# A change to a kernel

A Trainium2 kernel in raw Bass for eight cores. Each change is traced through the code before it is run; then its result is given, and at the end why.

## The inputs

The reference program's inputs, by name, type and shape, before any split over the cores:

~~~text
L0_attn_x: float32 [8, 4096, 1024]
L0_attn_bv_q: float32 [16, 64]
L0_attn_bv_k: float32 [16, 64]
L0_attn_bv_v: float32 [16, 64]
L0_ffn_w_gate: int32 [3072, 1024]
L0_ffn_w_up: int32 [3072, 1024]
L0_ffn_w_down: int32 [1024, 3072]
L1_attn_W_qkv: float32 [1024, 3072]
L1_attn_b_qkv: float32 [3072]
L1_attn_ln_w: float32 [1024]
L1_attn_ln_b: float32 [1024]
L1_ffn_packed_weight: int32 [262144]
L1_ffn_weight_scale: float32 [1]
L1_ffn_bias: float32 [1024]
~~~

## The kernel

This version passes the check below. Parts that the changes do not touch are left out, as marked.

~~~python
import numpy as np
import concourse.bass as bass
import concourse.mybir as mybir
import concourse.bass_utils as bass_utils
from contextlib import ExitStack
F32 = mybir.dt.float32
BF16 = mybir.dt.bfloat16
I32 = mybir.dt.int32
AF = mybir.ActivationFunctionType
ALU = mybir.AluOpType
AX = mybir.AxisListType
T = 4096
D = 1024
NB = 8
NH = 24
EPS = 1e-5
NF = 3
BANKS = 7
LOADS = 60
L_WD, L_QK, L_V, L_WT = 24, 48, 52, 56
# ... lines 21 to 26 stand in the diff
WRING = 5
JOBS = 8
SW = (128, 256, 384, 384, 256, 128)
# ... lines 30 to 33 left out
def attention_visits(b):
    n = 4 * b + 4
    first = 8 * sum(4 * i + 4 for i in range(b))
    out = []
    width = lambda p: 1 - p / 4 if p < 4 else 1
    due = {}
# ... lines 40 to 43 left out
    def sums(group):
        items = [("av", b, first + 4 * j + k) for j in group for k in range(4)]
        if (group[-1] + 1) % (b + 1) == 0:
            items.append(("oe", b, group[-1] // (b + 1)))
        return items, 0.2 + 0.9 * len(group)
    for r in range(4 * n):
        c, p = divmod(2 * r, n)
        items, time = [], 0.0
        if r in due:
            items, time = sums(due[r])
        behind = 6 if b else 4
# ... lines 55 to 68 stand in the diff
            for _, scored, items in attention_visits(b) for item in items]
def norm_items(stage, b):
    a, f, t = "a" + stage, "b" + stage, "t" + stage
# ... lines 72 to 74 left out
def dense_items(b):
    out = []
    for h in range(NH):
# ... lines 78 to 86 left out
    for kind, i in (("a2", 2), ("a2", 3), ("b2", 2), ("b2", 3), ("t2", 2), ("t2", 3)):
        out.append((1.4, (kind, b, i)))
    out += [(1.8, ("q", b, o)) for o in range(8)]
    out.append((1.8, ("r", b, 0)))
# ... lines 91 to 94 left out
def last_items():
    b = LAST
    half = lambda g: ([("q", b, 8 * g + o) for o in range(8)] + [("r", b, g)])
# ... lines 98 to 104 stand in the diff
    norm = lambda i: [("a2", b, i), ("a2", b, i + 1), ("b2", b, i), ("b2", b, i + 1)]
    t2 = lambda i: [("t2", b, i), ("t2", b, i + 1)]
# ... lines 107 to 125 stand in the diff
def prep_items(b):
    out = [("xl", b, i) for i in range(4)] if b != 1 else []
    for kind, i in (("pa", 0), ("pa", 1), ("pb", 0), ("pa", 2), ("pb", 1), ("pt", 0), ("pa", 3),
                    ("pb", 2), ("pt", 1), ("pb", 3), ("pt", 2), ("pt", 3)):
        out.append((kind, b, i))
    return out + [("ks", b, 0)]
def merged(*streams):
    return [item for _, item in merged_at(*streams)]
def merged_at(*streams):
    out = []
    for s, (lo, hi, items) in enumerate(streams):
        total, done = sum(cost for cost, _ in items) or 1.0, 0.0
        for n, (cost, item) in enumerate(items):
# ... lines 139 to 141 left out
def tensor_time(kind, b, i):
    if kind in ("a1", "b1", "t1") or kind in ("a2", "b2", "t2") and i > 1:
        return 1.0
    if kind == "s":
        return 9 * (BANDS if b < LAST else HALVES)[i][2] / 2300
    if kind in ("q", "r") and b == LAST:
        return 0.9
    if kind == "ot":
        return 0.5
    return {"pt": 0.5, "t1": 0.5, "t2": 0.5, "t3": 0.5, "pr": 1.8, "pc": 4.0, "g": 1.8, "u": 1.8,
            "y": 1.8, "q": 1.8, "r": 1.8, "v": 1.8, "o": 0.65, "z": 1.8}.get(kind, 0.0)
def placed(rest, visits):
    total = sum(tensor_time(*item) for item in rest)
    after = list(zip(visits, visits[1:]))
    gaps = lambda pace: [max(0.0, pace * one[1] - two[0]) for one, two in after]
    low, high = 0.0, 1000.0
    for _ in range(60):
# ... lines 159 to 172 stand in the diff
    seq = prep_items(0)[:4] + [("fa", 0, 0)] + prep_items(0)[4:]
    seq += [("w0", 0, 0), ("rc", 0, 0)] + [("wx", 0, n) for n in range(6)]
    seq += merged((0.0, 1.0, attention_items(0)), (0.9, 1.7, product), (1.001, 1.5, norm_items("1", 0)),
                  (1.3, 1.75, spread(prep_items(1))))
    streams = [(1.03, 1.35, spread([("wx", 0, n) for n in range(6, 12)])),
               (1.12, 1.28, spread([("tu", 0, i) for i in range(2)])),
# ... lines 179 to 197 stand in the diff
        return [LOADS * b + i]
    if b == LAST and kind == "q" and i > 7:
        return [LOADS * NB + (i - 8) // 2]
    if b == LAST and kind in ("v", "z") and i % 4:
        first = LOADS * NB + (4 if i % 4 == 1 else 8) + 8 * (kind == "z") + 2 * (i // 4)
        return [first, first + 1]
    if kind == "q":
        return [LOADS * b + L_QK + i // 2]
    if kind == "y":
        return [LOADS * b + L_WD + i]
    if kind in ("v", "z"):
        first = {"v": L_V + 2 * (i // 4), "z": L_WT + 2 * (i // 4)}[kind]
        return [LOADS * b + first, LOADS * b + first + 1]
    return []
class Use:
    def __init__(self, bank, turn):
        self.bank, self.turn, self.number = bank, turn, None
class Load:
    def __init__(self, which):
        self.which, self.slot, self.before, self.turn, self.last = which, None, None, 0, None
# ... lines 218 to 225 left out
        last = 1 + n % 2 if n < L_WD else 0
# ... lines 227 to 229 left out
class Plan:
    def __init__(self):
# ... lines 232 to 239 left out
        self.use, self.job, self.load = {}, {}, {}
        place = {item: n for n, item in enumerate(base)}
        left, turns, held, n = [-1] * BANKS, [0] * BANKS, [], 0
        scored = max(place[item] for item in base if item[0] == "qk")
        self.slice = {}
        def take(item):
            banks = BANKS if item[1] == LAST and place[item[0:3]] > scored + 8 else NF
            bank = min((k for k in range(banks) if k not in held), key=lambda k: left[k])
            self.use[item] = Use(bank, turns[bank])
            left[bank], turns[bank] = place[item[0:3]], turns[bank] + 1
# ... lines 250 to 268 stand in the diff
                self.job[item] = len(self.job)
            for one in loads_of(*item):
                self.load.setdefault(one, Load(one)).last = item
        free = [None] * WRING
        turns = {}
        for one in self.load.values():
            one.slot = min(range(WRING), key=lambda s: -1 if free[s] is None else place[free[s].last])
            one.before, free[one.slot] = free[one.slot], one
            turns[one.slot, one.converts] = one.turn = turns.get((one.slot, one.converts), 0) + 1
# ... lines 278 to 288 stand in the diff
            kind = {"pa": "pb", "ap": "bp"}.get(kind, "b" + kind[1])
            assert place[kind, b, i] < place[jobs[n]]
        self.converted = {one.tile: one for one in self.load.values() if one.stores}
        todo = list(self.load.values())
        self.seq = []
        chunk, summed, stored, at = CHUNKS, -1, -1, -1
        for item in base:
            if item[0] == "w0":
                while todo[0].before is None:
# ... lines 298 to 315 left out
class Prog:
    def __init__(self, nc, es):
# ... lines 318 to 334 left out
        sb = lambda name, shape, dt: es.enter_context(nc.sbuf_tensor(name, shape, dt))
        self.con = {n: sb("c_" + n, [128, w], F32) for n, w in cols.items()}
        self.idf = sb("idf", [128, 128], F32)
        self.idb = sb("idb", [128, 128], BF16)
        self.tri2 = sb("tri2", [128, 2, 128], BF16)
        self.band = sb("band", [128, 384], BF16)
        self.half = sb("half", [128, 1], F32)
        self.b2 = [sb(f"b2{n}", [128, 8, 2], BF16) for n in "qk"]
        self.cq = sb("cq", [128, 8], F32)
# ... lines 344 to 351 stand in the diff
        assert CHUNKS == 8
        self.qh = [sb(f"qh{i}", [128, 512], BF16) for i in range(2)]
        self.at = [sb(f"at{i}", [128, 2, 512], BF16) for i in range(ATS)]
        self.aout = (self.x[2].bitcast(BF16).ap().rearrange("p i d -> p (i d)")
                     .rearrange("p (t n j) -> p t n j", t=8, n=8))
        self.of = [sb(f"of{i}", [128, 512], F32) for i in range(2)]
        self.xnt = [sb(f"xnt{i}", [128, D], BF16) for i in range(2)]
        self.xq = [sb(f"xq{i}", [128, D], BF16) for i in range(2)]
        self.fm = sb("fm", [128, 8, 512], BF16)
        self.fq = sb("fq", [128, 8, 512], BF16)
        self.sg = [sb(f"sg{i}", [128, 512], F32) for i in range(2)]
# ... lines 363 to 368 stand in the diff
        self.hk = self.h[:, 8192:12288].rearrange("p (c k) -> p c k", c=8)
        self.pki = self.fm.bitcast(I32).ap().rearrange("p c k -> p (c k)")
        self.tmp = self.xq[0].bitcast(I32)
        kl = self.kl.ap().rearrange("p c k -> p (c k)")
        self.unpacked = [kl[:, 0:2048], kl[:, 2048:4096]]
        self.vl = sb("vl", [128, 6, D], BF16)
        self.w = [sb(f"w{i}", [128, 2048], BF16) for i in range(WRING)]
        vl = self.vl.ap().rearrange("p t d -> p (t d)")
        klf = self.kl.ap().rearrange("p c k -> p (c k)")
# ... lines 378 to 386 left out
        self.cs = [sb(f"cs{i}", [128, 1], F32) for i in range(2)]
        self.inv = [sb(f"inv{i}", [128, 1], F32) for i in range(4)]
        ps = lambda name, shape, dt: es.enter_context(nc.psum_tensor(name, shape, dt))
        self.S = [ps(f"S{i}", [128, 2, 512], F32) for i in range(2)]
        self.O = ps("O", [128, 512], F32)
        self.F = [ps(f"F{i}", [128, 512], F32) for i in range(NF)]
        self.Fb = [f.bitcast(BF16)[:] for f in self.F]
        for S in self.S:
# ... lines 395 to 397 left out
        sem = lambda n: es.enter_context(nc.semaphore(n))
        self.ld, self.io, self.msk, self.sgn, self.scl = map(sem, "ld io msk sgn scl".split())
        self.ldr = sem("ldr")
        self.al, self.b2d, self.pcd, self.pce = map(sem, "al b2d pcd pce".split())
        self.ast = sem("ast")
        self.tun, self.tst = sem("tun"), [sem(f"tst{i}") for i in range(2)]
        self.xl = [sem(f"xl{i}") for i in range(4)]
        self.cl = [sem(f"cl{i}") for i in range(CHUNKS)]
        self.wl = [sem(f"wl{i}") for i in range(WRING)]
        self.wc = [sem(f"wc{i}") for i in range(WRING)]
# ... lines 408 to 414 stand in the diff
        self.qs, self.qk, self.sa, self.mk, self.av, self.oe = map(sem, "qs qk sa mk av oe".split())
        self.ls, self.lv, self.la, self.lp, self.vb, self.xb = map(sem, "ls lv la lp vb xb".split())
        self.kvt = sem("kvt")
        self.qb = sem("qb")
        self.sd, self.pl, self.zs, self.xd, self.ch, self.cn, self.pb = map(sem, "sd pl zs xd ch cn pb".split())
# ... lines 420 to 430 stand in the diff
        if b == LAST:
            return self.fq[:].rearrange("p c k -> p (c k)")[:, s0:s0 + n]
        return self.h[:, 6656 + s0:6656 + s0 + n]
    def centred(self, n):
# ... lines 435 to 441 stand in the diff
        e.wait_ge(sem, value)
def wait_free(e, G, u):
    wait(e, G.fr[u.bank], u.turn)
def wait_freed(e, G, item):
    u = G.plan.use[item]
    e.wait_ge(G.fr[u.bank], u.turn + 1)
def wait_filled(e, G, item):
    number = G.plan.slice[item] if item[0] == "y" else G.plan.use[item].number
    e.wait_ge(G.pf, number + 1)
def wait_weights(e, G, load):
    one = G.plan.load[load]
    e.wait_ge((G.wc if one.converts else G.wl)[one.slot], 16 * one.turn)
def wait_slot(e, G, one):
    if one.before is not None:
        wait_filled(e, G, one.before.last)
        if one.before.stores:
            e.wait_ge(G.wst[one.slot], 16 * one.before.stored)
def sync_program(G, e):
    P = G.plan
    back, names = set(), list(G.cin)
    for kind, b, i in P.seq:
        if kind == "xl":
            wait(e, G.ost, 64 * (b - 2))
# ... lines 465 to 476 left out
        elif kind == "ks" and b > 1:
            for n in range(4):
                wait_freed(e, G, ("pt", b, n))
            e.dma_start(out=G.kvd[:, b, :, 0:512].rearrange("c p k -> p c k"),
                        in_=G.keys(b)).then_inc(G.kvs, 16)
# ... lines 482 to 498 left out
        elif kind == "wl" and not P.load[i].converts:
# ... lines 500 to 512 left out
            elif one.n < L_WT:
                first = P.converted[one.tile]
                e.wait_ge(G.wst[first.slot], 16 * first.stored)
# ... lines 516 to 521 left out
        for load in loads_of(kind, b, i):
            one = P.load[load]
            if one.stores and load not in back:
                wait_weights(e, G, load)
                e.dma_start(out=G.wb[one.tile], in_=G.w[one.slot][:]).then_inc(G.wst[one.slot], 16)
                back.add(load)
    e.wait_ge(G.ost, 64 * NB)
def gpsimd_program(G, e):
    P = G.plan
    def rstd(item):
        J = P.job[item]
# ... lines 533 to 542 left out
    e.memset(G.half[:], -0.5).then_inc(G.io, 1)
    e.wait_ge(G.io, 2)
    for item in P.seq:
        kind, b, i = item
        if kind in NORMS:
# ... lines 548 to 554 left out
        elif kind == "b3":
            e.wait_ge(*((G.ch, 6 * (4 * b + i) + 1) if b < LAST else (G.cn, i + 1)))
            e.tensor_tensor(out=G.x[b % 3][:, i, :], in0=G.x[b % 3][:, i, :], in1=G.con["bias"][:],
                            op=ALU.add).then_inc(G.pb, 1)
# ... lines 559 to 569 left out
        elif kind == "ks" and b < 2:
            e.wait_ge(G.vb, 4 * b + 4)
            e.dma_start(out=G.kvd[:, b, :, 512:1024].rearrange("c p d -> p c d"),
                        in_=G.values(b).rearrange("p c i d -> p c (i d)")).then_inc(G.vst0, 16)
# ... lines 574 to 580 stand in the diff
            for name in list(G.cin)[G.ncols:]:
                e.dma_start(out=G.con[name][:], in_=G.cin[name][:]).then_inc(G.ldr, 16)
            e.dma_start(out=G.pki, in_=G.pk[:]).then_inc(G.ldr, 16)
def scalar_program(G, a):
    P = G.plan
    def attend(b, g):
        _, c, p = P.step[g]
        n = 512 - 128 * p if p < 4 else 512
        a.wait_ge(G.qk, g + 1)
        wait(a, G.av, g - ATS + 1)
        a.activation(out=G.at[g % ATS][:, :, 0:n], in_=G.S[g % 2][:, :, 0:n], func=AF.Sigmoid,
                     scale=0.5).then_inc(G.sa, 1)
# ... lines 593 to 596 left out
    for item in P.seq:
        kind, b, i = item
# ... lines 599 to 601 left out
        if kind == "b3" and b == LAST:
            J = P.job["a3", b, i]
            a.wait_ge(G.lv, J + 1)
            a.activation(out=G.centred(4 * b + i)[0], in_=G.x[b % 3][:, i, :], func=AF.Identity,
                         bias=G.mv[J % JOBS][:, 0:1], scale=-1.0).then_inc(G.cn, 1)
            continue
        if kind not in ("pr", "g", "q", "r", "o") and (kind != "t3" or b < LAST):
            continue
        u = P.use[item]
        F, freed = G.F[u.bank], G.fr[u.bank]
        a.wait_ge(G.pf, u.number + 1)
# ... lines 613 to 616 left out
        elif kind == "g":
            if i > 1 or b:
                wait_freed(a, G, ("u", b if i > 1 else b - 1, (i - 2) % NH))
            a.activation(out=G.sg[i % 2][:], in_=F[:], func=AF.Sigmoid,
                         scale=1.0 / 127.0).then_inc(G.sd, 1)
        elif kind == "q":
            if b == 0 and i == 0:
                a.wait_ge(G.pcd, 5)
            o, lo, n = (i, 0, 512) if b < LAST else (i % 8, i // 8 * 256, 256)
            if b == LAST and i == 0:
                wait_filled(a, G, ("y", b, 11))
            if b == LAST and i == 8:
                wait_filled(a, G, ("y", b, 23))
            a.activation(out=G.h[:, o * 512 + lo:o * 512 + lo + n], in_=F[:, 0:n], func=AF.Identity,
                         bias=G.cq[:, o:o + 1], scale=1.0 / 512.0).then_inc(freed, 1)
        elif kind == "t3":
            a.activation(out=G.fm[:, :, i * 128:(i + 1) * 128],
                         in_=G.Fb[u.bank][:, 0:1024].rearrange("p (c k) -> p c k", c=8), func=AF.Copy
# ... lines 635 to 646 stand in the diff
                         ).then_inc(freed, 1)
def tensor_program(G, t):
    P = G.plan
    def scores(b, g):
        _, c, p = P.step[g]
        if b and p % 4 == 0:
            t.wait_ge(G.cl[g // 4 % CHUNKS], 16 * (g // 4 // CHUNKS))
        if p == 0:
            t.wait_ge(G.qs, 8 * b + c + 1)
        wait(t, G.sa, g - 1)
        q0 = 128 * p if p < 4 else 0
        keys, Q = G.kv[g // 4 % CHUNKS] if b else G.fq[:, c, :], G.qh[c % 2]
        for h in (0, 1):
            r = slice(64 * h, 64 * h + 64)
            mm = t.matmul(G.S[g % 2][:, h, 0:512 - q0], keys[r, p % 4 * 128:p % 4 * 128 + 128],
                          Q[r, q0:512], start=True, stop=True)
        mm.then_inc(G.qk, 1)
    def sums(b, g):
        _, c, p = P.step[g]
        m = 8 * b + c
        t.wait_ge(G.sa, g + 1)
        if p < 4:
            t.wait_ge(G.mk, 4 * m + p + 1)
        if p == 0:
            wait(t, G.oe, m)
        q0 = 128 * p if p < 4 else 0
        values = G.kv[g // 4 % CHUNKS][:, 512 + p % 4 * 128:640 + p % 4 * 128] if b else (
            G.vst[:, c, p, :])
        for h in (0, 1):
            mm = t.matmul(G.O[64 * h:64 * h + 64, q0:512], values[:, 64 * h:64 * h + 64],
                          G.at[g % ATS][:, h, 0:512 - q0], start=p == 0, stop=p == 4 * b + 3,
                          tile_position=(0, 64 * h))
        mm.then_inc(G.av, 1)
    def turn_bf16(part, u):
        for c in range(8):
            mm = t.transpose(G.Fb[u.bank][:, c * 128:(c + 1) * 128], part(c), G.idb[:])
        mm.then_inc(G.pf, 1)
    def turn_f32(src, u):
        for i in range(4):
            mm = t.transpose(G.F[u.bank][:, i * 128:(i + 1) * 128], src[:, i * 128:(i + 1) * 128],
                             G.idf[:])
# ... lines 688 to 710 stand in the diff
            for j in range(4):
                h0 = (n % 6 * 4 + j) * 512 + i * 128
                mm = t.matmul(G.F[u.bank][:], G.h[:, h0:h0 + 128],
                              weights(load)[:, j * 512:j * 512 + 512],
                              start=n % 6 == 0 and j == 0, stop=n % 6 == 5 and j == 3)
            if k or n % 6 == 5:
                mm.then_inc(G.pf, 1)
    def turned(b, dc):
        k0 = 4 * b % 6 * 128
# ... lines 720 to 722 left out
    def product(n, u):
        it, jh = divmod(n, 2)
        for oc in range(8):
            wq, wk = G.wq_at[it // 2], G.wk_at[oc // 2]
            w0, k0 = (it % 2 * 8 + oc) * 128, oc % 2 * 1024 + jh * 512
            mm = t.matmul(G.F[u.bank][:], wq[:, w0:w0 + 128], wk[:, k0:k0 + 512], start=oc == 0,
                          stop=oc == 7)
        mm.then_inc(G.pf, 1)
    def bias_products(u):
        bq, bk = G.b2
        F = G.F[u.bank]
        for n in range(8):
            for oc in range(8):
                k0 = oc % 2 * 1024 + n * 128
                t.matmul(F[:, 2 * n:2 * n + 2], G.wk_at[oc // 2][:, k0:k0 + 128], bq[:, oc, :],
                         start=oc == 0, stop=oc == 7)
            for oc in range(8):
                w0 = (n % 2 * 8 + oc) * 128
                t.matmul(F[:, 16 + 2 * n:18 + 2 * n], G.wq_at[n // 2][:, w0:w0 + 128], bk[:, oc, :],
                         start=oc == 0, stop=oc == 7)
        for n in range(16):
# ... lines 744 to 756 stand in the diff
                mm = t.matmul(G.F[u.bank][0:1, lo:hi], G.wtk[:, dc:dc + 1], keys, start=dc == 0 and lo == 0,
                              stop=dc == 7 and hi == (512 if half is None else 256))
        mm.then_inc(G.pf, 1)
    def band_scores(b, i, u):
        j, q0, width = (BANDS if b < LAST else HALVES)[i]
        k0 = (4 * b - 2 + j) % 6 * 128
        for dc in range(8):
            mm = t.matmul(G.F[u.bank][:, 0:width], G.kl[:, dc, k0:k0 + 128],
                          G.h[:, dc * 512 + q0:dc * 512 + q0 + width], start=dc == 0, stop=False)
        mm = t.matmul(G.F[u.bank][:, 0:width], G.ones[:], G.srow[:, q0:q0 + width], start=False,
                      stop=True)
        mm.then_inc(G.pf, 1)
    def band_sums(b, i, half, u):
        tiles = G.banded(b, i)
        for n, (j, s0) in enumerate(tiles):
            mm = t.matmul(G.F[u.bank][:], G.masked(b, s0, 128),
# ... lines 773 to 792 stand in the diff
            turn_bf16(lambda c: G.values(b)[:, c, i, :], u)
        elif kind in ("t1", "t2"):
            k = 8 * b + 4 * (kind == "t2") + i
# ... lines 796 to 798 left out
        elif kind == "t3":
            t.wait_ge(G.qb, 4 * b + i + 1)
            wait_free(t, G, u)
            turn_bf16(lambda c: G.xq[i % 2][:, c * 128:(c + 1) * 128], u)
        elif kind == "ot":
            t.wait_ge(G.oe, 8 * b + i + 1)
# ... lines 805 to 816 stand in the diff
            wait_free(t, G, u)
            product(i, u)
# ... lines 819 to 821 left out
            bias_products(u)
        elif kind == "r":
# ... lines 824 to 839 stand in the diff
            wait_freed(t, G, ("r", b, half))
            wait_free(t, G, u)
            band_scores(b, i, u)
        elif kind == "o":
            if b < LAST:
# ... lines 845 to 847 left out
                wait_freed(t, G, ("v", b, 4 + i // 2))
                wait_freed(t, G, ("s", b, (2, 3, 6, 7)[i // 2]))
# ... lines 850 to 859 stand in the diff
    def statistics(item, row):
        J = P.job[item]
# ... lines 862 to 869 left out
    def normalise(item, out, row, done):
        J = P.job[item]
# ... lines 872 to 878 stand in the diff
        z, zi = G.centred(n)
        v.wait_ge(G.lp, J + 1)
        c0 = 6 * n if b < LAST else 24 * LAST + 5 * i - 1
        if b < LAST:
            v.tensor_scalar(out=z, in0=G.x[b % 3][:, i, :], scalar1=mean, scalar2=None,
                            op0=ALU.subtract).then_inc(G.ch, 1)
            v.wait_ge(G.ch, c0 + 1)
        else:
            v.wait_ge(G.cn, i + 1)
        v.reduce_max(out=mx[:], in_=z, axis=AX.X, apply_absolute_value=True).then_inc(G.ch, 1)
        v.wait_ge(G.ch, c0 + 2)
        v.tensor_scalar(out=am[:], in0=mx[:], scalar1=rs, scalar2=1e-5, op0=ALU.mult,
                        op1=ALU.max).then_inc(G.ch, 1)
        v.wait_ge(G.ch, c0 + 3)
        v.reciprocal(out=ri[:], in_=am[:]).then_inc(G.ch, 1)
        v.tensor_scalar(out=G.inv[n % 4][:], in0=am[:], scalar1=con["wsc"][:], scalar2=1.0 / 127.0,
                        op0=ALU.mult, op1=ALU.mult)
# ... lines 896 to 901 stand in the diff
        v.wait_ge(G.ch, c0 + 6)
        if n > 1:
            wait_filled(v, G, ("t3", (n - 2) // 4, (n - 2) % 4))
        v.tensor_scalar(out=G.xq[n % 2][:], in0=zi, scalar1=127.0, scalar2=None,
                        op0=ALU.min).then_inc(G.qb, 1)
    def wait_filled_tile(k):
        if k > 1:
            v.wait_ge(G.pf, P.t_use(k - 2) + 1)
    def unpack(n):
        half, g = divmod(n, 2)
        out = G.unpacked[n % 2].rearrange("p (c s r) -> p c s r", c=4, s=2)
        wait(v, G.tst[n % 2], 16 * (n // 2))
        if n == 0:
            G.values_stored(v, 1)
        for k in range(4):
            s, c = divmod(k, 2)
            pk = G.pki[:, 1024 * g + 512 * c:1024 * g + 512 * c + 512]
            wait(v, G.tun, 8 * n + 2 * k)
# ... lines 920 to 926 left out
    for out, val, op in ((G.idf[:], 0.0, ALU.is_equal), (G.idb[:], 0.0, ALU.is_equal),
                         (G.tri2[:, 0, :], 0.0, ALU.is_ge), (G.tri2[:, 1, :], 0.0, ALU.is_ge)):
        v.tensor_scalar(out=out, in0=G.iot[:, 0:128], scalar1=val, scalar2=None,
                        op0=op).then_inc(G.msk, 1)
    v.tensor_scalar(out=G.band[:, 0:256], in0=G.iot[:, 0:256], scalar1=0.0, scalar2=None,
# ... lines 932 to 939 stand in the diff
        if kind == "pa":
            v.wait_ge(*((G.x1l[i], 16) if b == 1 else (G.xl[i], 16 * max(b, 1))))
# ... lines 942 to 951 left out
        elif kind == "qs":
# ... lines 953 to 966 left out
            elif i == 0:
                for n in range(4):
                    wait_freed(v, G, ("pt", 0, n))
            if 8 * b + i > 1:
                v.wait_ge(G.qk, P.unit_end[8 * b + i - 2] + 1)
            v.tensor_scalar(out=G.qh[i % 2][:], in0=G.kv[g // 4 % CHUNKS][:, 0:512] if b else G.fq[:, i, :],
                            scalar1=con["bvq"][:, i:i + 1], scalar2=None,
                            op0=ALU.mult).then_inc(G.qs, 1)
        elif kind == "qk":
            if P.step[i][2] < 4:
                at = G.at[i % ATS][:, :, 0:128]
                v.wait_ge(G.sa, i + 1)
                v.tensor_tensor(out=at, in0=at, in1=G.tri2[:], op=ALU.mult).then_inc(G.mk, 1)
        elif kind == "oe":
            m = 8 * b + i
            v.wait_ge(G.av, P.unit_end[m] + 1)
            if m > 1:
                wait_filled(v, G, ("ot", (m - 2) // 8, (m - 2) % 8))
            v.tensor_scalar(out=G.of[i % 2][:], in0=G.O[:], scalar1=con["bvv"][:, i:i + 1],
                            scalar2=None, op0=ALU.mult).then_inc(G.oe, 1)
        elif kind == "a1":
            wait_freed(v, G, ("ot", b, 7))
# ... lines 989 to 992 left out
        elif kind in ("b1", "b2"):
# ... lines 994 to 1000 left out
        elif kind == "bp":
            n, J = 4 * b + i, P.job["ap", b, i]
            z = G.centred(n)[0]
# ... lines 1004 to 1009 left out
                                   op0=ALU.mult, op1=ALU.add).then_inc(G.xd, 1)
        elif kind == "a3":
# ... lines 1012 to 1018 stand in the diff
                part = x[:, 2 * (i // 12) + k, i // 6 % 2 * 512:i // 6 % 2 * 512 + 512]
                v.wait_ge(G.pf, u.number + 1)
                v.scalar_tensor_tensor(out=part, in0=G.F[u.bank][:], scalar=1.0 / 127.0, in1=part,
                                       op0=ALU.mult, op1=ALU.add).then_inc(G.fr[u.bank], 1)
        if kind not in USES_BANK or kind in ("pr", "q", "r", "o") or kind == "t3" and b == LAST:
            continue
        u = P.use[item]
# ... lines 1026 to 1034 stand in the diff
            fm, k0 = G.fq if kind == "t1" else G.fm, i * 128
            if kind == "t2":
                fm, k0 = G.kl, (4 * b + i) % 6 * 128
# ... lines 1038 to 1045 stand in the diff
            one = lambda n: F[:, n:n + 16].rearrange("p (c k) -> p c k", k=2)
            v.tensor_copy(out=G.cq[:], in_=one(0)[:, :, 0]).then_inc(G.pcd, 1)
            v.tensor_copy(out=G.wtf[:], in_=one(16)[:, :, 0]).then_inc(G.pcd, 1)
            v.tensor_copy(out=G.bb[:], in_=F[0:1, 32:34]).then_inc(G.pcd, 1)
# ... lines 1050 to 1052 left out
            v.scalar_tensor_tensor(out=G.bb[:, 1:2], in0=G.bb[:, 0:1], scalar=1.0, in1=G.bb[:, 1:2],
# ... lines 1054 to 1061 left out
        elif kind == "ot":
            part = x[:, :, i * 128:(i + 1) * 128]
            v.tensor_tensor(out=part, in0=part, in1=F[:].rearrange("p (i d) -> p i d", i=4),
                            op=ALU.add).then_inc(freed, 1)
        elif kind == "g":
            v.wait_ge(G.sd, NH * b + i + 1)
# ... lines 1068 to 1075 left out
        elif kind == "v":
            half = i // 4
# ... lines 1078 to 1080 left out
        elif kind == "s":
# ... lines 1082 to 1084 left out
            v.tensor_tensor(out=G.masked(b, SO[j] + beyond, width), in0=F[:, 0:width],
                            in1=G.band[:, m0:m0 + width], op=ALU.mult).then_inc(freed, 1)
        elif kind == "z":
            n, half = 4 * b + i % 4, i // 4
            part = x[:, i % 4, half * 512:half * 512 + 512]
            v.wait_ge(G.pb, n + 1)
            v.scalar_tensor_tensor(out=part, in0=F[:], scalar=G.inv[n % 4][:], in1=part,
                                   op0=ALU.mult, op1=ALU.add).then_inc(freed, 1)
# ... lines 1093 to 1099 stand in the diff
                block.sync(lambda e: sync_program(G, e))
                block.gpsimd(lambda e: gpsimd_program(G, e))
                block.scalar(lambda a: scalar_program(G, a))
                block.tensor(lambda t: tensor_program(G, t))
                block.vector(lambda v: vector_program(G, v))
        _NC.append(nc)
    return _NC[0]
def _stage_consts(inputs):
    f32 = np.float32
    g = lambda k: np.asarray(inputs[k])
    rows = lambda a: np.ascontiguousarray(np.broadcast_to(a.astype(f32).reshape(1, -1), (128, a.size)))
# ... lines 1111 to 1143 left out
~~~

## The check

Each version is built for the chip and then run in the instruction-level simulator with its race detector on. The run must end, and the outputs must be finite and agree with the reference within bounds. A version can fail by a data race, a semaphore race, a deadlock, NaN or inf, wrong values, a read of memory that it has not written, or a refusal by the build. The simulator fills memory that was never written with NaN and refuses most reads of bytes that still belong to an earlier tile.

## Change 1, to the kernel above

~~~diff
--- before.py
+++ after.py
@@ -21,6 +21,7 @@
 TILES = 44
 LAST = NB - 1
 LEAD = 0.06
+AHEAD = (0.06,)*8
 CHUNKS = 8
 ATS = 6
 GROUP = 1
@@ -55,14 +56,17 @@
         if 2 * r > behind and (2 * r - behind) % n == 0:
             items.append(("ot", b, (2 * r - behind) // n - 1))
             time += 0.5
-        if r == 0:
+        if r == 0 and b < 2:
             items.append(("qs", b, 0))
-        if p == n - 2 and c < 7:
-            items.append(("qs", b, c + 1))
+        if p == n - 2 and (c < 7 or 0 < b < LAST):
+            items.append(("qs", b, c + 1) if c < 7 else ("qs", b + 1, 0))
         g = first + 2 * r
         both = width(p) + width(p + 1)
-        out.append((time + 0.1 + 0.23 * both, both, items + [("qk", b, g), ("qk", b, g + 1)]))
-    last = sums(due[4 * n + 1])[0] + [("ot", b, 7)]
+        items += [("qk", b, g), ("qk", b, g + 1)]
+        if r == 0 and b > 1:
+            items.append(("ot", b - 1, 7))
+        out.append((time + 0.1 + 0.23 * both, 0.4 + 0.8 * both, items))
+    last = sums(due[4 * n + 1])[0] + ([("ot", b, 7)] if b in (0, LAST) else [])
     return out + [(0.0, 0.0, [("ot", b, 6)] + last if n == 4 else last)]
 def attention_items(b):
     return [(scored / 2, item) if item[0] == "qk" else (0.0, item)
@@ -98,7 +102,7 @@
     v = lambda i: [("v", b, i), ("v", b, 4 + i)]
     values = lambda g: [("v", b, 4 * h + 2 * g + k) for h in (0, 1) for k in (0, 1)]
     sums = lambda i: [("o", b, 2 * i), ("o", b, 2 * i + 1), ("ap", b, i)]
-    chain = lambda i: [("bp", b, i), ("a3", b, i), ("b3", b, i)]
+    chain = lambda i: [("bp", b, i), ("a3", b, i), ("b3", b, i), ("c3", b, i)]
     turn = lambda i: [("t3", b, i)]
     rows = lambda i: [("z", b, i), ("z", b, 4 + i), ("st", b, i)]
     y = lambda lo, hi: [("y", b, n) for n in range(lo, hi)]
@@ -107,19 +111,27 @@
     s = lambda *js: [("s", b, j) for j in js]
     return (y(0, 13) + norm(0) + y(13, 16) + t2(0) + half(0) + s(0, 1, 2) + v(0) + sums(0)
             + y(16, 20) + chain(0) + y(20, 24) + norm(2) + v(1) + s(3) + sums(1) + turn(0) + rows(0) + t2(2) + half(1) + chain(1)
-            + s(4, 5, 6) + v(2) + sums(2) + turn(1) + s(7) + v(3) + sums(3) + [("bp", b, 2)] + rows(1) + [("a3", b, 2), ("bp", b, 3), ("b3", b, 2), ("a3", b, 3)]
-            + turn(2) + [("b3", b, 3)] + rows(2) + turn(3) + rows(3))
+            + s(4, 5, 6) + v(2) + sums(2) + turn(1) + s(7) + v(3) + sums(3) + [("bp", b, 2)] + rows(1) + [("a3", b, 2), ("bp", b, 3), ("b3", b, 2), ("c3", b, 2), ("a3", b, 3)]
+            + turn(2) + [("b3", b, 3), ("c3", b, 3)] + rows(2) + turn(3) + rows(3))
 def late_items(b):
     out = []
-    for s in range(7):
+    for s in range(8):
+        if s < 4:
+            out += [(1.0, ("o", b, 2 * s)), (1.0, ("o", b, 2 * s + 1))]
         if 2 <= s < 6:
-            out.append((2.0, ("b3", b, s - 2)))
+            out.append((1.5, ("b3", b, s - 2)))
+        if 3 <= s < 7:
+            out.append((1.0, ("t3", b, s - 3)))
+        if 1 <= s < 5:
+            out.append((1.5, ("bp", b, s - 1)))
+        if 2 <= s < 6:
+            out.append((1.0, ("c3", b, s - 2)))
+        if 1 <= s < 5:
+            out.append((1.5, ("a3", b, s - 1)))
         if s < 4:
-            out += [(1.0, ("o", b, 2 * s)), (1.0, ("o", b, 2 * s + 1)), (1.0, ("ap", b, s))]
-        if 1 <= s < 5:
-            out += [(1.5, ("bp", b, s - 1)), (1.5, ("a3", b, s - 1))]
-        if s >= 3:
-            out += [(1.0, ("t3", b, s - 3)), (1.0, ("z", b, s - 3))]
+            out.append((1.0, ("ap", b, s)))
+        if 3 <= s < 7:
+            out.append((1.0, ("z", b, s - 3)))
     for i in range(4):
         out += [(1.0, ("z", b, 4 + i)), (0.0, ("st", b, i))]
     return out
@@ -159,14 +171,23 @@
         pace = (low + high) / 2
         low, high = (pace, high) if sum(gaps(pace)) < total else (low, pace)
     out, due, time = [], 0.0, 0.0
-    rest = list(rest)
+    rest = [(item, tensor_time(*item)) for item in rest]
     for (_, _, items), gap in zip(visits, gaps(pace) + [0.0]):
-        while rest and time + tensor_time(*rest[0]) / 2 < due:
-            time += tensor_time(*rest[0])
-            out.append(rest.pop(0))
+        while rest:
+            item, cost = rest[0]
+            whole = item[0] not in SPLIT or cost < tensor_time(*item)
+            if time + cost * (0.5 if whole else 0.75) < due:
+                time += cost
+                out.append(rest.pop(0)[0])
+            elif not whole and time + cost / 4 < due:
+                time += cost / 2
+                out.append(("h" + item[0], *item[1:]))
+                rest[0] = (item, cost / 2)
+            else:
+                break
         out += items
         due += gap
-    return out + rest
+    return out + [item for item, _ in rest]
 def order():
     spread = lambda items: [(1.0, i) for i in items]
     product = [(1.8, ("pr", 0, n)) for n in range(16)] + [(4.0, ("pc", 0, 0))]
@@ -179,19 +200,22 @@
                (1.46, 1.54, spread([("tu", 0, i) for i in range(2, 4)]))]
     for b in range(NB):
         if b > 1:
-            streams.append((b - 0.5, b - 0.15 - LEAD, spread(prep_items(b))))
+            start = b - AHEAD[b - 1]
+            streams.append((start - 0.45, start - 0.12, spread(prep_items(b))))
         if b:
             streams.append((b + 1 - LEAD + 0.002, b + 1.002, norm_items("1", b)))
         streams.append((b + 1, b + 2 if b < LAST else b + 1.57, dense_items(b)))
         streams.append((b + 2, b + (2.36 if b < LAST - 1 else 2.5), late_items(b) if b < LAST else spread(last_items())))
     rest = merged_at(*streams)
     for b in range(1, NB):
-        lo = 1.12 if b == 1 else b - LEAD
-        part = [item for at, item in rest if lo <= at < b + 1 - LEAD]
-        seq += [item for at, item in rest if (b - LEAD if b > 1 else 0.0) <= at < lo]
+        lo, hi = 1.12 if b == 1 else b - AHEAD[b - 1], b + 1 - AHEAD[b]
+        part = [item for at, item in rest if lo <= at < hi]
+        seq += [item for at, item in rest if at < lo] if b == 1 else []
         seq += placed(part, attention_visits(b))
-    return seq + [item for at, item in rest if at >= NB - LEAD]
+    return seq + [item for at, item in rest if at >= hi]
 USES_BANK = ("pt", "ot", "pr", "pc", "t1", "g", "u", "t2", "q", "r", "v", "s", "o", "t3", "z")
+SPLIT = ("g", "u", "y", "q", "v", "z")
+HALF = tuple("h" + kind for kind in SPLIT)
 NORMS = ("pa", "a1", "a2", "ap", "a3")
 def loads_of(kind, b, i):
     if kind in ("g", "u"):
@@ -250,19 +274,28 @@
             return bank
         for item in base:
             kind, b, i = item
+            if kind in HALF and kind != "hy":
+                assert not held
+                take((kind[1:], b, i))
             if kind in USES_BANK:
-                take(item)
+                if item not in self.use:
+                    take(item)
                 self.use[item].number = n
                 n += 1
-            if kind == "y" and i % 6 == 0:
+            if kind in ("y", "hy") and i % 6 == 0 and not held:
                 held = [take(("y", b, i, 0))]
                 held.append(take(("y", b, i, 1)))
+            if kind == "hy" and i % 6 == 5:
+                self.use["y", b, i - 5, 0].number, n = n, n + 1
             if kind == "y":
                 if i % 6 == 5:
+                    first, second = (self.use["y", b, i - 5, k] for k in (0, 1))
+                    if first.number is None:
+                        first.number, n = n, n + 1
+                    second.number = n
                     for k in (0, 1):
-                        self.use["y", b, i - 5, k].number = n + k
                         left[held[k]] = place[item]
-                    held, n = [], n + 1
+                    held = []
                 self.slice[item] = n
                 n += 1
             if item[0] in NORMS:
@@ -278,11 +311,11 @@
             if one.stores:
                 turns[one.slot] = one.stored = turns.get(one.slot, 0) + 1
         for b in range(NB - 1):
-            assert place["o", b, 7] < place["u", b + 1, 13] and place["b3", b, 3] < place["u", b + 1, 16]
+            assert all(place["c3", b, k] < place["u", b + 1, 4 * u] for k, u in enumerate((2, 4, 5)))
+            assert b > NB - 4 or place["ks", b + 2, 0] < place["o", b, 6] < place["c3", b, 3] < place["pt", b + 3, 0]
+            assert place["o", b, 7] < place["u", b + 1, 13]
             assert place["v", b, 7] < place["t3", b, 0] < place["z", b, 7] < place["t2", b + 1, 0]
             assert place["u", b, NH - 1] < place["t1", b + 1, 0]
-            assert b == 0 or place["u", b - 1, NH - 1] < place["pt", b + 1, 0]
-            assert b == 0 or place["ks", b + 1, 0] < place["t1", b, 0]
         jobs = list(self.job)
         for n in range(JOBS, len(jobs)):
             kind, b, i = jobs[n - JOBS]
@@ -344,8 +377,8 @@
         self.wtk = sb("wtk", [128, 8], BF16)
         self.wtf = sb("wtf", [128, 8], F32)
         self.bb = sb("bb", [1, 2], F32)
-        self.srow = sb("srow", [1, 512], BF16)
-        self.ones = sb("ones", [1, 128], BF16)
+        self.srow = sb("srow", [128, 512], BF16)
+        self.ones = sb("ones", [128, 128], BF16)
         self.x = [sb(f"x{i}", [128, 4, D], F32) for i in range(3)]
         self.vst = sb("vst", [128, 8, 4, 128], BF16)
         self.kv = [sb(f"kv{i}", [128, 1024], BF16) for i in range(CHUNKS)]
@@ -363,6 +396,7 @@
         self.h = sb("h", [128, NH * 512], BF16)
         self.hf, self.hi = self.h.bitcast(F32), self.h.bitcast(I32)
         self.iot = self.sg[0]
+        self.kst = sb("kst", [128, 8, 512], BF16)
         self.kl = sb("kl", [128, 8, 6 * 128], BF16)
         klf = self.kl.ap().rearrange("p c k -> p (c k)")
         self.vkl = klf[:, 0:4096].rearrange("p (c i d) -> p c i d", c=8, i=4)
@@ -408,7 +442,7 @@
         self.wst = [sem(f"wst{i}") for i in range(WRING)]
         self.wx = [sem(f"wx{i}") for i in range(12)]
         self.x1l = [sem(f"x1l{i}") for i in range(4)]
-        self.kst, self.vst0 = sem("kst"), sem("vst0")
+        self.kss, self.vst0 = sem("kss"), sem("vst0")
         self.kvs, self.ost = sem("kvs"), sem("ost")
         self.pf = sem("pf")
         self.fr = [sem(f"fr{i}") for i in range(BANKS)]
@@ -420,11 +454,11 @@
     def values(self, b):
         return self.vkl if b == 1 else self.vst[:]
     def keys_stored(self, e, b):
-        e.wait_ge(*((self.kst, 16 * (b + 1)) if b < 2 else (self.kvs, 16 * (b - 1))))
+        e.wait_ge(*((self.kss, 16 * (b + 1)) if b < 2 else (self.kvs, 16 * (b - 1))))
     def values_stored(self, e, b):
         e.wait_ge(*((self.vst0, 16 * (b + 1)) if b < 2 else (self.kvt, 16 * (b - 1))))
     def keys(self, b):
-        return self.hk if b == 1 else self.fq[:]
+        return self.hk if b == 1 else self.kst[:] if b else self.fq[:]
     def banded(self, b, i):
         return [(j, SO[j] + 128 * (i - max(j - 2, 0))) for j in (i, i + 1, i + 2) if b or j > 1]
     def masked(self, b, s0, n):
@@ -435,7 +469,10 @@
         if n // 4 == LAST:
             row = self.x[(LAST + 1) % 3]
             return row[:, n % 4, :], row.bitcast(I32)[:, n % 4, :]
-        z0 = 4096 + n % 2 * 1024
+        if n % 4 == 3:
+            kst = self.kst[:].rearrange("p c k -> p (c k)")
+            return kst.bitcast(F32)[:, 0:1024], kst.bitcast(I32)[:, 0:1024]
+        z0 = (2048, 4096, 5120)[n % 4]
         return self.hf[:, z0:z0 + 1024], self.hi[:, z0:z0 + 1024]
 def wait(e, sem, value):
     if value > 0:
@@ -574,7 +611,7 @@
             for n in range(4):
                 wait_freed(e, G, ("pt", b, n))
             e.dma_start(out=G.kvd[:, b, :, 0:512].rearrange("c p k -> p c k"),
-                        in_=G.keys(b)).then_inc(G.kst, 16)
+                        in_=G.keys(b)).then_inc(G.kss, 16)
         elif kind == "wx":
             e.dma_start(out=G.wb[L_WD + i], in_=G.wd[i]).then_inc(G.wx[i], 16)
         elif kind == "rc":
@@ -635,12 +672,14 @@
                          ).then_inc(freed, 1)
         elif kind == "r":
             lo, n = (0, 512) if b < LAST else (256 * i, 256)
-            a.activation(out=G.srow[:, lo:lo + n], in_=F[0:1, 0:n], func=AF.Identity, bias=G.bb[:, 1:2],
+            a.activation(out=G.srow[0:1, lo:lo + n], in_=F[0:1, 0:n], func=AF.Identity, bias=G.bb[:, 1:2],
                          scale=1.0 / 512.0).then_inc(freed, 1)
         elif kind == "o":
             n, z0 = 4 * b + i // 2, i % 2 * 512
             if b < LAST:
-                wait(a, G.qb, n - 1)
+                wait(a, G.qb, 4 * b)
+                if i == 6:
+                    G.keys_stored(a, b + 2 if b < LAST - 1 else LAST)
             elif i == 0:
                 a.wait_ge(G.ost, 64 * LAST)
             a.activation(out=G.centred(n)[0][:, z0:z0 + 512], in_=F[:], func=AF.Copy
@@ -688,23 +727,25 @@
         mm.then_inc(G.pf, 1)
     def weights(load):
         return G.w[P.load[load].slot]
-    def features(load, w0, u):
-        for dc in range(8):
+    def features(load, w0, u, part):
+        for dc in part:
             mm = t.matmul(G.F[u.bank][:], weights(load)[:, w0 + dc * 128:w0 + dc * 128 + 128],
                           G.fq[:, dc, :], start=dc == 0, stop=dc == 7)
-        mm.then_inc(G.pf, 1)
-    def token_rows(tile, loads, u):
-        for dc in range(8):
+        if dc == 7:
+            mm.then_inc(G.pf, 1)
+    def token_rows(tile, loads, u, part):
+        for dc in part:
             if dc % 4 == 0:
                 wait_weights(t, G, loads[dc // 4])
             mm = t.matmul(G.F[u.bank][:], tile(dc),
                           weights(loads[dc // 4])[:, dc % 4 * 512:dc % 4 * 512 + 512],
                           start=dc == 0, stop=dc == 7)
-        mm.then_inc(G.pf, 1)
-    def down(b, n):
+        if dc == 7:
+            mm.then_inc(G.pf, 1)
+    def down(b, n, part):
         load = LOADS * b + L_WD + n
         wait_weights(t, G, load)
-        for k in (0, 1):
+        for k in [p // 4 for p in part[::4]]:
             u, i = P.use["y", b, n - n % 6, k], 2 * (n // 12) + k
             if n % 6 == 0:
                 wait_free(t, G, u)
@@ -744,13 +785,14 @@
             mm = t.matmul(F[0:1, 32:34], bq[:, n // 2, n % 2:n % 2 + 1], bk[:, n // 2, :],
                           start=n == 0, stop=n == 15)
         mm.then_inc(G.pf, 1)
-    def scored(b, load, half, w0, u):
-        for dc in range(8):
+    def scored(b, load, half, w0, u, part):
+        for dc in part:
             for keys, lo, hi in turned(b, dc) if half is None else ((turned(b, dc)[half][0], 0, 256),):
                 mm = t.matmul(G.F[u.bank][:, lo:hi], weights(load)[:, w0 + dc * 128:w0 + dc * 128 + 128],
                               keys, start=dc == 0 and lo == 0, stop=dc == 7 and hi == (512 if half is None
                                                                                        else 256))
-        mm.then_inc(G.pf, 1)
+        if dc == 7:
+            mm.then_inc(G.pf, 1)
     def row(b, half, u):
         for dc in range(8):
             for keys, lo, hi in turned(b, dc) if half is None else ((turned(b, dc)[half][0], 0, 256),):
@@ -773,20 +815,26 @@
                           G.vl[:, (4 * b - 2 + j) % 6, half * 512:half * 512 + 512], start=n == 0,
                           stop=n == len(tiles) - 1)
         mm.then_inc(G.pf, 1)
-    t.wait_ge(G.msk, 7)
+    t.wait_ge(G.msk, 9)
+    begun = None
     for item in P.seq:
         kind, b, i = item
+        part = range(8)
+        if kind in HALF:
+            kind, part, begun = kind[1:], range(4), (kind[1:], b, i)
+        elif item == begun:
+            part, begun = range(4, 8), None
         if kind == "qk":
             scores(b, i)
         elif kind == "av":
             sums(b, i)
         elif kind == "y":
-            if i == 0:
-                wait_freed(t, G, ("u", b, NH - 1))
-            down(b, i)
+            if i < 6 and part[0] == 0:
+                wait_freed(t, G, ("u", b, 4 * i + 3))
+            down(b, i, part)
         if kind not in USES_BANK:
             continue
-        u, loads = P.use[item], loads_of(*item)
+        u, loads = P.use[kind, b, i], loads_of(kind, b, i)
         if kind == "pt":
             t.wait_ge(G.vb, 4 * b + i + 1)
             wait_free(t, G, u)
@@ -805,12 +853,13 @@
             wait_free(t, G, u)
             turn_f32(G.of[i % 2], u)
         elif kind in ("g", "u"):
-            if kind == "g" and i == 0:
-                for n in range(4):
-                    wait_freed(t, G, ("t1", b, n))
-            wait_weights(t, G, loads[0])
-            wait_free(t, G, u)
-            features(loads[0], 1024 * (kind == "u"), u)
+            if part[0] == 0:
+                if kind == "g" and i == 0:
+                    for n in range(4):
+                        wait_freed(t, G, ("t1", b, n))
+                wait_weights(t, G, loads[0])
+                wait_free(t, G, u)
+            features(loads[0], 1024 * (kind == "u"), u, part)
         elif kind == "pr":
             if i == 0:
                 t.wait_ge(G.al, 128)
@@ -824,16 +873,18 @@
             wait_free(t, G, u)
             row(b, i if b == LAST else None, u)
         elif kind == "q":
-            if i % 8 == 0:
-                for n in range(4) if b < LAST else (i // 4, i // 4 + 1):
-                    wait_freed(t, G, ("t2", b, n))
-            wait_weights(t, G, loads[0])
-            wait_free(t, G, u)
-            scored(b, loads[0], i // 8 if b == LAST else None, 1024 * (i % 2), u)
+            if part[0] == 0:
+                if i % 8 == 0:
+                    for n in range(4) if b < LAST else (i // 4, i // 4 + 1):
+                        wait_freed(t, G, ("t2", b, n))
+                wait_weights(t, G, loads[0])
+                wait_free(t, G, u)
+            scored(b, loads[0], i // 8 if b == LAST else None, 1024 * (i % 2), u, part)
         elif kind == "v":
-            wait_free(t, G, u)
+            if part[0] == 0:
+                wait_free(t, G, u)
             k0 = (4 * b + i % 4) % 6 * 128
-            token_rows(lambda dc: G.kl[:, dc, k0:k0 + 128], loads, u)
+            token_rows(lambda dc: G.kl[:, dc, k0:k0 + 128], loads, u, part)
         elif kind == "s":
             half = i // 4 if b == LAST else 0
             wait_freed(t, G, ("q", b, 8 * half + 7))
@@ -850,10 +901,11 @@
             wait_free(t, G, u)
             band_sums(b, i // 2, i % 2, u)
         elif kind == "z":
-            wait_freed(t, G, ("t3", b, i % 4))
-            wait_free(t, G, u)
+            if part[0] == 0:
+                wait_freed(t, G, ("t3", b, i % 4))
+                wait_free(t, G, u)
             k0 = i % 4 * 128
-            token_rows(lambda dc: G.fm[:, dc, k0:k0 + 128], loads, u)
+            token_rows(lambda dc: G.fm[:, dc, k0:k0 + 128], loads, u, part)
 def vector_program(G, v):
     P = G.plan
     con = G.con
@@ -872,7 +924,7 @@
         v.wait_ge(G.lp, J + 1)
         v.tensor_scalar(out=out, in0=row, scalar1=G.mv[J % JOBS][:, 0:1], scalar2=G.rs[J % JOBS][:],
                         op0=ALU.subtract, op1=ALU.mult).then_inc(done, 1)
-    def quantise(b, i):
+    def scale(b, i):
         n, J = 4 * b + i, P.job["a3", b, i]
         mean, rs = G.mv[J % JOBS][:, 0:1], G.rs[J % JOBS][:]
         mx, am, ri, cs = G.mx[n % 2], G.am[n % 2], G.ri[n % 2], G.cs[n % 2]
@@ -896,6 +948,11 @@
         v.wait_ge(G.ch, c0 + 4)
         v.tensor_scalar(out=cs[:], in0=ri[:], scalar1=rs, scalar2=127.0 if b < LAST else -127.0,
                         op0=ALU.mult, op1=ALU.mult).then_inc(G.ch, 1)
+    def clip(b, i):
+        n = 4 * b + i
+        c0 = 6 * n if b < LAST else 24 * LAST + 5 * i - 1
+        cs = G.cs[n % 2]
+        z, zi = G.centred(n)
         v.wait_ge(G.ch, c0 + 5)
         v.tensor_scalar(out=zi, in0=z, scalar1=cs[:], scalar2=-128.0, op0=ALU.mult,
                         op1=ALU.max).then_inc(G.ch, 1)
@@ -932,8 +989,11 @@
                     op0=ALU.is_ge).then_inc(G.msk, 1)
     v.tensor_scalar(out=G.band[:, 256:384], in0=G.iot[:, 0:128], scalar1=-1.0, scalar2=None,
                     op0=ALU.is_le).then_inc(G.msk, 1)
-    v.memset(G.ones[:], 1.0).then_inc(G.msk, 1)
-    v.wait_ge(G.msk, 7)
+    v.memset(G.ones[:], 0.0).then_inc(G.msk, 1)
+    v.memset(G.srow[:], 0.0).then_inc(G.msk, 1)
+    v.wait_ge(G.msk, 8)
+    v.memset(G.ones[0:1, :], 1.0).then_inc(G.msk, 1)
+    v.wait_ge(G.msk, 9)
     for item in P.seq:
         kind, b, i = item
         x = G.x[b % 3]
@@ -1012,7 +1072,9 @@
             v.wait_ge(G.xd, 4 * b + i + 1)
             statistics(item, x[:, i, :])
         elif kind == "b3":
-            quantise(b, i)
+            scale(b, i)
+        elif kind == "c3":
+            clip(b, i)
         elif kind == "y" and i % 6 == 5:
             for k in (0, 1):
                 u = P.use["y", b, i - 5, k]
@@ -1026,9 +1088,8 @@
         F, Fb, freed = G.F[u.bank], G.Fb[u.bank], G.fr[u.bank]
         v.wait_ge(G.pf, u.number + 1)
         if kind == "pt":
-            if b > 1:
-                G.keys_stored(v, 0 if b == 2 else b - 1)
-                wait_freed(v, G, ("u", b - 2, NH - 1))
+            if b > 2:
+                G.keys_stored(v, b - 1)
             v.tensor_copy(out=G.keys(b)[:, :, i * 128:(i + 1) * 128],
                           in_=Fb[:, 0:1024].rearrange("p (c k) -> p c k", c=8)).then_inc(freed, 1)
         elif kind in ("t1", "t2", "t3"):
@@ -1038,8 +1099,8 @@
                 if b == 0 and i == 0:
                     v.wait_ge(G.tst[0], 32)
                     v.wait_ge(G.tst[1], 32)
-            if kind == "t1" and i == 0:
-                G.keys_stored(v, b + 1 if 0 < b < NB - 1 else 0)
+            if kind == "t1" and b == i == 0:
+                G.keys_stored(v, 0)
             v.tensor_copy(out=fm[:, :, k0:k0 + 128],
                           in_=Fb[:, 0:1024].rearrange("p (c k) -> p c k", c=8)).then_inc(freed, 1)
         elif kind == "pc":
@@ -1093,7 +1154,7 @@
 _NC = []
 def _get_nc():
     if not _NC:
-        nc = bass.Bass("TRN2", target_bir_lowering=False)
+        nc = bass.Bass("TRN2", target_bir_lowering=False, dynamic_dma_scratch_size=8192)
         with ExitStack() as es:
             G = Prog(nc, es)
             with nc.Block() as block:
~~~

### Trace

1. The diff in order, without judgement.
 - `attention_visits`: `qs(b+1,0)` moves into visits b for 0<b<7. `ot(b-1,7)` moves into the first visit of b for b>1. Pacing times change.
 - `last_items`, `late_items`: new item `c3`, new order.
 - `placed`: items of `SPLIT` may be emitted as `h…` plus the full item.
 - `order`: `AHEAD`, all 0.06.
 - `Plan`: bank and `pf` numbers for halves; new assertions.
 - `srow` and `ones` get 128 partitions; new SBUF `kst`; semaphore `kst` becomes `kss`.
 - `keys` and `centred` use `kst`; three h slots are used.
 - Scalar: `srow[0:1]`, new waits at `o`.
 - Tensor: `part` loops, `msk` 9, `y` waits.
 - Vector: `scale`/`clip`, memsets, waits removed at `pt` and `t1`.
 - DMA scratch becomes 8192.

2. Can `a1` meet `wait_freed(v, G, ("ot", b, 7))` before its own `ot`? Vector both waits and frees, so that order would hang. For b=1, `norm_items("1", 1)` starts at 1.942, in the part of visits(2), whose lo is 1.94. In `placed` the first visit has due=0, and `time + cost*… < 0` is false, so its items, `ot(1,7)` among them, come before every rest item. Blocks 0 and 7 keep `ot(b,7)` in `last`. For block 7 the norm is at 7.942, after hi=7.94. `oe(2,1)` has m=17 and waits for `ot(1,7)`, also earlier. The order holds.

3. Does every `qs` exist once, and is `qh` free? Blocks 0 and 1 get `(b,0)` at r==0; visits 1 to 6 emit `(b+1,0)` at c=7, p=n-2. For b=1, n=8, this is r=31. `qs(2,0)` waits for `qk` of unit 14, the previous user of `qh[0]`, complete by then; unit 15 uses `qh[1]`. Its chunk load is placed by lines left out; prep(2) ends at 1.82 against 1.94, and the ring has 8 chunks.

4. Are halves accumulated correctly? `hg` runs dc 0..3 with start at dc==0. `begun` makes the full item run 4..7, and only dc==7 increments `pf`. The number is assigned at the full item, so it matches. `take` at `hg` sets `left` to the full item's place, the largest so far, so an `ot` in between takes one of the other two banks. The F banks are separate 2 KiB banks, so another start flag does not clear this group's bits (the Trainium skill, PSUM page). For `v`, `wait_weights` falls at dc=0 and dc=4, one in each half.

5. `y` halves: `part[::4]` gives [0], [4] or [0,4], so k is 0, 1 or both. At i=5, `hy` increments once and takes `first.number=n`; `y` then gives second and slice numbers. Unsplit: first n, second n+1, slice n+1, two increments. At i=0 `not held` stops a second take. Counts agree. `assert not held` would trip on a g, z or v half inside a y group. g/u come before y; late items end at 0.36 of the block, and g/u take about 0.49. The `y` wait on `u(b,4i+3)` for i<6 covers tiles 4i..4i+3, and i>=6 reads the same 24 tiles.

6. Do the centred slots collide? hf 2048 is bf16 4096..6143, tiles 8..11; 4096 is tiles 16..19; 5120 is tiles 20..23. `masked` is 6656..8191 and the q outputs 0..4095, disjoint. Assertions put c3(0), c3(1), c3(2) before u 8, 16, 20 of the next block. Estimates for block 6, the tightest: c3(0) at about 0.16 of a block against u8 at 0.21; c3(1) 0.26 against 0.40; c3(2) 0.35 against 0.50. The build should accept them. ACT's `o` needs the earlier `y` readers finished; PE completes in order and ACT waits on `pf`.

7. Slot 3 is kst. Who else holds it? Keys of b>=2, read by the `ks` DMA. `o(b,6)` waits for `keys_stored(b+2)`: b=0 gives kvs>=16, b=4 gives 80, b=5 and 6 give 96. All those stores are earlier: prep(b+2) ends at b+1.82, late(b) starts at b+2. `pt(b+3,0)` follows `c3(b,3)`: late ends at b+2.36, prep starts at b+2.49. `pt(3)` waits for kvs 16, the keys 2 store. Each block's centred rows have four slots, so `wait(a, G.qb, 4 * b)` frees all of the previous block.

8. Removed waits: `pt` and `t1` shared fq; with kst they no longer do, apart from block 0, which keeps `keys_stored(v, 0)`. Store 1 of hk is waited for, if anywhere, on lines left out; the removed lines waited only on store 0 or kvs there, so nothing is lost.

9. `scale` increments `ch` five times for b<7 and `clip` once: c0+5, then c0+6, the old totals. Could `cs[n%2]` be overwritten between? Late order is b3(s-2), bp, c3(s-2), with no other b3 between. `clip(n)` waits for `t3(n-2)`: c3(s-2) needs t3(s-4), emitted at step s-1. In `last_items`, c3(3) needs t3(1), earlier.

10. `ones` and `srow`: six masks, then memsets 7 and 8, wait 8, row 0 set to 1 as 9. PE waits for 9. Rows 1..127 are zero in both, so the K=128 product adds only row 0 and reads no NaN. ACT writes `srow[0:1]` after a PE `pf`, hence after the memsets.

11. Space: kst is 8*512*2 = 8192 bytes and scratch falls 16384-8192 = 8192. `srow` and `ones` already reserved their bytes on every partition. Net zero. The smaller ring must still serve Pool DMAs; the Trainium skill gives no figure that forbids it.

12. The riskiest access is ACT's write of centred row 3 into kst. It is closed by `G.keys_stored(a, b + 2 …)` and the order assertion before `pt(b+3,0)`. What remains unproved is the unseen load placement and the schedule assertions, which the estimates satisfy. The forecast is a pass.

Verdict before the run: it passes the check (chance of passing: 73 in 100).

### Result

The version passed the check. It also gave the right result on a Trainium2 chip.

## Why change 1 passed

A near version failed with a data race:

~~~text
PsumBankConflict: PSUM bank conflict (core 0): DVE READ(F1) and the earlier PE WRITE(F1) both use PSUM bank 6, partitions 0-31, and nothing orders them: the earlier instruction is PE instruction #5826 and engine DVE is only synchronized with PE instructions through #5814.
Prior Instruction I-15945 :  PE Matmult out=[dt.float32@F1_set+384:[[512, 128], [1, 128]]] in=[dt.float32@idf_set:[[128, 128], [1, 128]], dt.float32@of1_set+384:[[512, 128], [1, 128]]] start_tensor_calc=True stop_tensor_calc=True is_transpose=True tile_size=(128, 128) tile_position=(0, 0)  update:S[pf]++1
[cut]
~~~

From that version to this one:

~~~diff
--- before.py
+++ after.py
@@ -286,10 +286,15 @@
                 held = [take(("y", b, i, 0))]
                 held.append(take(("y", b, i, 1)))
+            if kind == "hy" and i % 6 == 5:
+                self.use["y", b, i - 5, 0].number, n = n, n + 1
             if kind == "y":
                 if i % 6 == 5:
+                    first, second = (self.use["y", b, i - 5, k] for k in (0, 1))
+                    if first.number is None:
+                        first.number, n = n, n + 1
+                    second.number = n
                     for k in (0, 1):
-                        self.use["y", b, i - 5, k].number = n + k
                         left[held[k]] = place[item]
-                    held, n = [], n + 1
+                    held = []
                 self.slice[item] = n
                 n += 1
~~~

The easiest place to break is the `pf` count around a split `y` with `i % 6 == 5`. In `down`, `if k or n % 6 == 5:` makes the tensor engine increment `pf` already after k=0, so the `hy` item increments once and the later `y` item once more. An `ot` may stand between the two.

In Plan, `if kind == "hy" and i % 6 == 5:` takes that number at the place of the `hy` item. With count n there, the first bank gets n, an `ot` behind it n+1, and the second bank n+2. The `ot` reader then waits for `pf` >= n+2, which only its own last transpose gives.

The near version gave both bank numbers at `y` (`.number = n + k`). The `ot` was numbered n, its reader waited for n+1, and the `hy` increment met that. The message fits: a PE transpose from `of1_set` into F1, #5826, while DVE is synchronized only through #5814. The DVE instruction is not printed; it is likely the `ot` add. That PE and DVE must not meet in one bank and quadrant is a rule of the Trainium skill's PSUM page and of the message.

The unsplit case keeps the old numbers n, n+1 and slice n+1. The near version on a chip: not run.

The trace in hindsight. The forecast was right. Step 5 decided it: it matched the one `hy` increment with `first.number=n` and the remaining one with the second and slice numbers. It did not follow an `ot` between the halves, which is where the near version broke, and step 12 named kst as the riskiest access instead.

Step 3 on the chunk load, step 5 on the y group, step 6 on u places and the extent of `masked`, and step 8 on store 1 rested on left-out lines or estimates. The result settles that the schedule assertions hold, that `assert not held` never trips, that the space suffices, and that the smaller scratch serves this kernel's Pool DMAs.

To carry over. When an item is split in two and a shared completion semaphore is waited for by running number, check that the planner takes each number at the item where the engine really increments, including for items placed between the halves.
